# A change to a kernel

A Trainium2 kernel in Tile for eight cores. Each change is traced through the code before it is run; then its result is given, and at the end why.

## The inputs

From the reference program:

~~~python
kernel_name = 'mk_flamingo_gated_d1_seqx_r8_662c69'
~~~

The reference program's inputs, by name, type and shape, before any split over the cores:

~~~text
x: bfloat16 [16, 128, 256]
ctx_2048: bfloat16 [16, 128, 256]
g_xattn: bfloat16 [1]
g_ffn: bfloat16 [1]
L0_xattn_Wq: bfloat16 [256, 256]
L0_xattn_bq: bfloat16 [256]
L0_xattn_Wkv: bfloat16 [256, 512]
L0_xattn_bkv: bfloat16 [512]
L0_xattn_Wp: bfloat16 [256, 256]
L0_xattn_bp: bfloat16 [256]
L0_ffn_router_w: bfloat16 [32, 256]
L0_ffn_expert_bias: bfloat16 [32]
L0_ffn_gate_w: bfloat16 [32, 128, 256]
L0_ffn_up_w: bfloat16 [32, 128, 256]
L0_ffn_down_w: bfloat16 [32, 256, 128]
L0_ffn_shared_gate_w: bfloat16 [128, 256]
L0_ffn_shared_up_w: bfloat16 [128, 256]
L0_ffn_shared_down_w: bfloat16 [256, 128]
~~~

## The kernel

This version passes the check below.

~~~python
import math
import concourse.bass as bass
from concourse import mybir
from concourse.masks import make_identity
F32 = mybir.dt.float32
F16 = mybir.dt.float16
BF = mybir.dt.bfloat16
AF = mybir.ActivationFunctionType
ALU = mybir.AluOpType
AX = mybir.AxisListType
ALLC = ("core_a", "core_b", "hbm")
MAGIC = 12582912.0
LN255 = math.log(255.0)
LN255_HI = 5.5390625
GROUPS = [list(range(8))]
def input_shard_spec():
    return {
        "x": (ALLC, None, None),
        "ctx_2048": (ALLC, None, None),
        "L0_ffn_gate_w": (ALLC, None, None),
        "L0_ffn_up_w": (ALLC, None, None),
        "L0_ffn_down_w": (ALLC, None, None),
    }
def kernel(tc, ins, outs):
    nc = tc.nc
    V, S, G, T = nc.vector, nc.scalar, nc.gpsimd, nc.tensor
    out = outs[0]
    ins = {k: v[:] for k, v in ins.items()}
    with tc.sbuf_pool(name="cst", bufs=1) as cst, tc.sbuf_pool(name="wk", bufs=1) as wk:
        ms = tc.manual_schedule()
        ms.__enter__()
        pk_cm = tc.sbuf_pool(name="pk", bufs=1)
        pk = pk_cm.__enter__()
        ctx_sb = pk.tile([128, 2, 256], BF, name="ctx_sb")
        x_sb = cst.tile([128, 2, 256], BF, name="x_sb")
        wq = pk.tile([128, 2, 256], BF, name="wq")
        wkv = pk.tile([128, 2, 512], BF, name="wkv")
        wp = cst.tile([128, 4, 256], BF, name="wp")
        brow = cst.tile([1, 1024], BF, name="brow")
        gg = cst.tile([128, 2], BF, name="gg")
        rw = cst.tile([32, 256], BF, name="rw")
        eb = cst.tile([1, 32], BF, name="eb")
        wge = pk.tile([128, 5, 256], BF, name="wge")
        wue = pk.tile([128, 5, 256], BF, name="wue")
        wde = pk.tile([128, 5, 2, 128], BF, name="wde")
        nc.sync.dma_start(out=ctx_sb[:], in_=ins["ctx_2048"].rearrange("t p c -> p t c"))
        nc.scalar.dma_start(out=wkv[:], in_=ins["L0_xattn_Wkv"].rearrange("(k p) n -> p k n", p=128))
        nc.sync.dma_start(out=brow[0:1, 0:512], in_=ins["L0_xattn_bkv"][None, :])
        nc.scalar.dma_start(out=x_sb[:], in_=ins["x"].rearrange("t p c -> p t c"))
        nc.sync.dma_start(out=wq[:], in_=ins["L0_xattn_Wq"].rearrange("(k p) n -> p k n", p=128))
        nc.scalar.dma_start(out=wge[:, 0:4, :], in_=ins["L0_ffn_gate_w"].rearrange("e i d -> i e d"))
        nc.sync.dma_start(out=brow[0:1, 512:768], in_=ins["L0_xattn_bq"][None, :])
        nc.scalar.dma_start(out=wue[:, 0:4, :], in_=ins["L0_ffn_up_w"].rearrange("e i d -> i e d"))
        for e in range(4):
            nc.sync.dma_start(out=wde[:, e, :, :], in_=ins["L0_ffn_down_w"][e].rearrange("(b p) i -> p b i", p=128))
        nc.sync.dma_start(out=wge[:, 4, :], in_=ins["L0_ffn_shared_gate_w"])
        nc.sync.dma_start(out=wue[:, 4, :], in_=ins["L0_ffn_shared_up_w"])
        nc.sync.dma_start(out=wde[:, 4, :, :], in_=ins["L0_ffn_shared_down_w"].rearrange("(b p) i -> p b i", p=128))
        nc.sync.dma_start(out=rw[:], in_=ins["L0_ffn_router_w"])
        nc.sync.dma_start(out=eb[:], in_=ins["L0_ffn_expert_bias"][None, :])
        nc.sync.dma_start(out=gg[:, 0:1], in_=ins["g_xattn"][None, :].to_broadcast([128, 1]))
        nc.sync.dma_start(out=gg[:, 1:2], in_=ins["g_ffn"][None, :].to_broadcast([128, 1]))
        nc.sync.dma_start(out=brow[0:1, 768:1024], in_=ins["L0_xattn_bp"][None, :])
        idb = cst.tile([128, 128], BF, name="idb")
        idh = cst.tile([128, 128], F16, name="idh")
        make_identity(nc, idb[:])
        ones_b = cst.tile([128, 128], BF, name="ones_b")
        V.memset(ones_b[:], 1.0)
        ones_r = cst.tile([1, 256], BF, name="ones_r")
        V.memset(ones_r[:], 1.0)
        ones_f = cst.tile([128, 32], F32, name="ones_f")
        V.memset(ones_f[:], 1.0)
        neg1024 = cst.tile([128, 1], F16, name="neg1024")
        V.memset(neg1024[:], -1024.0)
        eps5 = cst.tile([128, 1], F32, name="eps5")
        V.memset(eps5[:], 1e-5)
        kstA = pk.tile([128, 2, 16, 32], F16, name="kstA")
        kstB = pk.tile([128, 2, 16, 32], F16, name="kstB")
        qst1 = pk.tile([128, 2, 16, 32], F16, name="qst1")
        qstA = pk.tile([128, 2, 16, 32], F16, name="qstA")
        qstB = cst.tile([128, 2, 16, 32], F16, name="qstB")
        wvp = pk.tile([128, 2, 16, 32], BF, name="wvp")
        bvp = pk.tile([1, 16, 32], BF, name="bvp")
        V.memset(kstB[:], 0.0)
        V.memset(kstB[:, :, :, 16:20], 1.0)
        G.memset(bvp[:], 0.0)
        G.memset(wvp[:], 0.0)
        V.memset(wp[:], 0.0)
        for j in range(4):
            nc.sync.dma_start(
                out=wp[32 * j : 32 * j + 16, :, :],
                in_=ins["L0_xattn_Wp"].rearrange("(g j d) n -> j d g n", g=4, j=4)[j],
            )
        ctxT = pk.tile([128, 2, 256], BF, name="ctxT")
        xT = pk.tile([128, 2, 256], BF, name="xT")
        vT = pk.tile([128, 4, 256], F32, name="vT")
        vd = pk.tile([128, 4, 256], F16, name="vd")
        vmine = cst.tile([128, 512], F16, name="vmine")
        vall = cst.tile([128, 8 * 512 + 16], F16, name="vall")
        vm1 = cst.tile([128, 4], F32, name="vm1")
        vm8 = cst.tile([128, 8, 4], F32, name="vm8")
        kmine = [cst.tile([128, 512], F16, name=f"kmine{g}") for g in range(4)]
        k0 = [cst.tile([128, 8, 256], F16, name=f"k0_{i}") for i in range(2)]
        kall = [None] + [cst.tile([128, 8, 512], F16, name=f"kall{g}") for g in range(1, 4)]
        def kpart(g, part):
            return k0[part][:] if g == 0 else kall[g][:, :, part * 256 : part * 256 + 256]
        qT1 = cst.tile([128, 4, 256], F16, name="qT1")
        qTA = cst.tile([128, 4, 256], F16, name="qTA")
        wmine = cst.tile([128, 4 * 768], BF, name="wmine")
        wsh = cst.tile([128, 768], BF, name="wsh")
        wall = cst.tile([128, 8, 4 * 768], BF, name="wall")
        rwT = cst.tile([128, 2, 32], BF, name="rwT")
        wsum = pk.tile([128, 512], F32, name="wsum")
        atH = cst.tile([128, 4, 256], F16, name="atH")
        atL = cst.tile([128, 4, 256], F16, name="atL")
        lsv = cst.tile([128, 4], F32, name="lsv")
        scq = cst.tile([128, 32], F32, name="scq")
        V.memset(vall[:, 4096:4112], 0.0)
        stats = wk.tile([128, 2, 6], F32, name="stats")
        mv = wk.tile([128, 2, 2], F32, name="mv")
        lnv = wk.tile([128, 2], F32, name="lnv")
        rstd = wk.tile([128, 2], F32, name="rstd")
        nmean = wk.tile([128, 2], F32, name="nmean")
        nmr = wk.tile([128, 2], F32, name="nmr")
        cvl = wk.tile([128, 4], F32, name="cvl")
        cv8 = wk.tile([128, 8, 4], F32, name="cv8")
        nmagic = wk.tile([128, 1], F32, name="nmagic")
        tg = cst.tile([128, 2], F32, name="tg")
        vmx = wk.tile([128, 4], F32, name="vmx")
        vrs = wk.tile([128, 4], F32, name="vrs")
        magic = wk.tile([128, 1], F32, name="magic")
        y_sb = [cst.tile([128, 256], BF, name=f"y_sb{t}") for t in range(2)]
        y_all = [cst.tile([128, 8, 256], BF, name=f"y_all{t}") for t in range(2)]
        x2 = [cst.tile([128, 256], F32, name=f"x2_{t}") for t in range(2)]
        hT = [cst.tile([128, 2, 128], F16, name=f"hT{t}") for t in range(2)]
        ebb = cst.tile([128, 32], F32, name="ebb")
        mhalf = cst.tile([128, 1], F32, name="mhalf")
        pbc = [cst.tile([128, 32, 128], F16, name=f"pbc{t}") for t in range(2)]
        pdr = [tc.dram_tile([32, 128], F16, name=f"pdr{t}") for t in range(2)]
        coll = tc.collective(
            replica_groups=GROUPS,
            shared_outs=[vm8[:], cv8[:], vall[:, 0:4096], wall[:]] + [k_[:] for k_ in k0 + kall[1:]] + [y_[:] for y_ in y_all],
            sems=11,
        )
        cc = coll.__enter__()
        def th(t):
            return t.rearrange("p t h d -> p (t h) d")
        def bc16(sc):
            return sc.unsqueeze(2).to_broadcast([128, 32, 16])
        pa_cm = tc.psum_pool(name="pa", bufs=1)
        pa = pa_cm.__enter__()
        def bank(shape, dtype):
            return pa.tile(shape, dtype, name="st", bufs=4)
        def s1_bank(shape, dtype):
            return pa.tile(shape, dtype, name="s1", bufs=3)
        G.tensor_copy(wvp[:, :, :, 0:16], wkv[:, :, 256:512].rearrange("p k (h d) -> p k h d", d=16))
        G.tensor_copy(bvp[0:1, :, 0:16], brow[0:1, 256:512].rearrange("p (h d) -> p h d", d=16))
        S.preload_act_table_set("natural_log_exp_and_others")
        pt = bank([128, 2, 256], BF)
        for k in range(2):
            for t in range(2):
                T.transpose(pt[:, k, t * 128 : t * 128 + 128], ctx_sb[:, t, k * 128 : k * 128 + 128], idb[:])
        V.tensor_copy(ctxT[:], pt[:])
        psk = bank([128, 2, 256], F32)
        for t in range(2):
            for k in range(2):
                T.matmul(psk[:, t, :], ctxT[:, k, t * 128 : t * 128 + 128], wkv[:, k, 0:256], start=(k == 0), stop=False)
            T.matmul(psk[:, t, :], ones_r[0:1, 0:128], brow[0:1, 0:256], start=False, stop=True)
        V.tensor_copy(idh[:], idb[:])
        for t in range(2):
            V.bn_stats(stats[:, t, :], x_sb[:, t, :])
            V.bn_aggr(mv[:, t, :], stats[:, t, :])
        V.tensor_scalar(nmean[:], mv[:, :, 0], -1.0, None, op0=ALU.mult)
        S.activation(lnv[:], mv[:, :, 1], AF.Ln, bias=eps5[:], scale=1.0)
        S.activation(rstd[:], lnv[:], AF.Exp, scale=-0.5)
        ptx = bank([128, 2, 256], BF)
        for k in range(2):
            for t in range(2):
                T.transpose(ptx[:, k, t * 128 : t * 128 + 128], x_sb[:, t, k * 128 : k * 128 + 128], idb[:])
        S.copy(xT[:], ptx[:])
        psw = bank([128, 512], F32)
        for k in range(2):
            T.matmul(psw[:, 0:256], ones_b[:], wq[:, k, :], start=(k == 0), stop=(k == 1))
        T.matmul(psw[:, 256:512], ones_r[0:1, 0:128], brow[0:1, 512:768], start=True, stop=True)
        S.copy(wsum[:], psw[:])
        qc = pk.tile([128, 2, 256], F32, name="qc")
        G.tensor_tensor(nmr[:], nmean[:], rstd[:], op=ALU.mult)
        for t in range(2):
            G.tensor_scalar(qc[:, t, :], wsum[:, 0:256], nmr[:, t : t + 1], 0.0, op0=ALU.mult, op1=ALU.add)
            G.tensor_tensor(qc[:, t, :], qc[:, t, :], wsum[:, 256:512], op=ALU.add)
        psq = bank([128, 2, 256], F32)
        for t in range(2):
            for k in range(2):
                T.matmul(psq[:, t, :], xT[:, k, t * 128 : t * 128 + 128], wq[:, k, :], start=(k == 0), stop=(k == 1))
        psv = [bank([128, 2, 256], F32) for _ in range(2)]
        for g in range(4):
            wv = [wvp[:, k, 4 * g : 4 * g + 4, :].rearrange("p h d -> p (h d)") for k in range(2)]
            for k in range(2):
                T.matmul(psv[g // 2][:, g % 2, :], wv[k], ctxT[:, k, :], start=(k == 0), stop=False)
            T.matmul(
                psv[g // 2][:, g % 2, :],
                bvp[0:1, 4 * g : 4 * g + 4, :].rearrange("p h d -> p (h d)"),
                ones_r[0:1, :],
                start=False,
                stop=True,
            )
        def w_prep(e, mk):
            pw = mk([128, 768], BF)
            for b in range(2):
                T.transpose(pw[:, b * 128 : b * 128 + 128], wge[:, e, b * 128 : b * 128 + 128], idb[:])
                T.transpose(pw[:, 256 + b * 128 : 384 + b * 128], wue[:, e, b * 128 : b * 128 + 128], idb[:])
                T.transpose(pw[:, 512 + b * 128 : 640 + b * 128], wde[:, e, b, :], idb[:])
            dst = wmine[:, e * 768 : e * 768 + 768] if e < 4 else wsh[:]
            S.copy(dst, pw[:])
        def quant_rows(src, tag):
            am = pk.tile([128, 32], F32, name="am" + tag)
            sc = pk.tile([128, 32], F32, name="sc" + tag)
            rs = pk.tile([128, 32], F32, name="rs" + tag)
            t1 = pk.tile([128, 32, 16], F32, name="t1" + tag)
            s3 = src.rearrange("p t (h d) -> p (t h) d", d=16)
            V.tensor_reduce(am[:], s3, op=ALU.max, axis=AX.X, apply_absolute_value=True)
            V.tensor_scalar(sc[:], am[:], 1.0 / 127.0, 1e-8, op0=ALU.mult, op1=ALU.max)
            V.reciprocal(rs[:], sc[:])
            V.tensor_tensor(t1[:], s3, bc16(rs[:]), op=ALU.mult)
            V.tensor_scalar(t1[:], t1[:], MAGIC, MAGIC, op0=ALU.add, op1=ALU.subtract)
            return t1, sc
        t1k, sck = quant_rows(psk[:], "k")
        kd = pk.tile([128, 32, 16], F32, name="kd")
        V.tensor_tensor(kd[:], t1k[:], bc16(sck[:]), op=ALU.mult)
        S.copy(th(kstA[:])[:, :, 0:16], kd[:])
        G.tensor_copy(th(kstB[:])[:, :, 0:16], kd[:])
        qf = pk.tile([128, 2, 256], F32, name="qf")
        def q_bias(t):
            V.scalar_tensor_tensor(qf[:, t, :], psq[:, t, :], rstd[:, t : t + 1], qc[:, t, :], op0=ALU.mult, op1=ALU.add)
        q_bias(0)
        V.tensor_tensor(th(kstA[:])[:, :, 16:32], kd[:], th(kstA[:])[:, :, 0:16], op=ALU.subtract)
        q_bias(1)
        G.memset(qstB[:], 0.0)
        G.memset(qstB[:, :, :, 18], LN255_HI)
        G.memset(qstB[:, :, :, 19], LN255 - LN255_HI)
        G.memset(magic[:], MAGIC)
        G.memset(nmagic[:], -MAGIC)
        def k_piece(g):
            ptk = s1_bank([128, 512], F16) if g == 0 else bank([128, 512], F16)
            for i, st in enumerate((kstA, kstB)):
                for t in range(2):
                    T.transpose(
                        ptk[:, i * 256 + t * 128 : i * 256 + t * 128 + 128],
                        st[:, t, 4 * g : 4 * g + 4, :].rearrange("p h d -> p (h d)"),
                        idh[:],
                    )
            if g == 0:
                for i in range(2):
                    S.copy(kmine[0][:, 256 * i : 256 * i + 256], ptk[:, 256 * i : 256 * i + 256])
                    cc.remote_dma_broadcast_einops(
                        k0[i][:], kmine[0][:, 256 * i : 256 * i + 256], remote_sem=cc.sems[(1, 10)[i]], repeat="R p f -> S p R f"
                    )
                return
            S.copy(kmine[g][:], ptk[:])
            cc.remote_dma_broadcast_einops(kall[g][:], kmine[g][:], remote_sem=cc.sems[1 + g], repeat="R p f -> S p R f")
        k_piece(0)
        w_prep(0, s1_bank)
        t1q, sq_ = quant_rows(qf[:], "q")
        S.copy(th(qst1[:])[:, :, 0:16], t1q[:])
        V.tensor_copy(th(qst1[:])[:, :, 16:32], t1q[:])
        V.tensor_scalar(scq[:], sq_[:], 0.25, None, op0=ALU.mult)
        for j in range(2):
            V.tensor_reduce(vm1[:, 2 * j : 2 * j + 2], psv[j][:], op=ALU.max, axis=AX.X, apply_absolute_value=True)
        cc.remote_dma_broadcast_einops(vm8[:], vm1[:], remote_sem=cc.sems[0], repeat="R p f -> S p R f")
        qd = pk.tile([128, 32, 16], F32, name="qd")
        G.tensor_tensor(qd[:], t1q[:], bc16(scq[:]), op=ALU.mult)
        def q_transposes(st, dst):
            for g0, g1 in ((0, 1), (1, 4)):
                ptq = (s1_bank if g0 == 0 and st is qst1 else bank)([128, (g1 - g0) * 256], F16)
                for g in range(g0, g1):
                    for t in range(2):
                        T.transpose(
                            ptq[:, (g - g0) * 256 + t * 128 : (g - g0) * 256 + t * 128 + 128],
                            st[:, t, 4 * g : 4 * g + 4, :].rearrange("p h d -> p (h d)"),
                            idh[:],
                        )
                S.copy(dst[:, g0:g1, :].rearrange("p g t -> p (g t)"), ptq[:])
        q_transposes(qst1, qT1)
        k_piece(1)
        for j in range(2):
            S.copy(vT[:, 2 * j : 2 * j + 2, :], psv[j][:])
        def q_rest1():
            for h_ in range(2):
                S.copy(th(qstA[:])[:, :, 16 * h_ : 16 * h_ + 16], qd[:])
            G.tensor_tensor(th(qstB[:])[:, :, 0:16], qd[:], th(qstA[:])[:, :, 0:16], op=ALU.subtract)
        def q_rest2():
            q_transposes(qstA, qTA)
        def v_scale():
            cc.wait_inc(cc.sems[0], 16, acquire=[vm8[:]])
            V.tensor_reduce(vmx[:], vm8[:].rearrange("p r c -> p c r"), op=ALU.max, axis=AX.X)
            V.tensor_scalar(vmx[:], vmx[:], 1.0 / 127.0, 1e-8, op0=ALU.mult, op1=ALU.max)
            V.reciprocal(vrs[:], vmx[:])
            for g in range(4):
                G.tensor_scalar(vT[:, g, :], vT[:, g, :], vrs[:, g : g + 1], MAGIC, op0=ALU.mult, op1=ALU.add)
        def v_acc():
            for g in range(4):
                S.activation(vd[:, g, :], vT[:, g, :], AF.Identity, bias=nmagic[:], accum_out=cvl[:, g : g + 1])
            S.activation(lsv[:], vmx[:], AF.Ln)
        def v_send():
            ptv = bank([128, 2, 4, 4, 32], F16)
            for t in range(2):
                for g in range(4):
                    T.transpose(ptv[:, t, g].rearrange("p h d -> p (h d)"), vd[:, g, t * 128 : t * 128 + 128], idh[:])
            S.copy(
                vmine[:].rearrange("p (a d) -> p a d", d=16), ptv[:].rearrange("p t g h d -> p (t g h) d")[:, :, 0:16]
            )
            cc.remote_dma_broadcast_einops(
                vall[:, 0:4096].rearrange("p (r f) -> p r f", r=8), vmine[:], remote_sem=cc.sems[5], repeat="R p f -> S p R f"
            )
            cc.remote_dma_broadcast_einops(cv8[:], cvl[:], remote_sem=cc.sems[9], repeat="R p f -> S p R f")
        def w_send():
            cc.remote_dma_broadcast_einops(wall[:], wmine[:], remote_sem=cc.sems[6], repeat="R p f -> S p R f")
            prw = bank([128, 2, 32], BF)
            for k in range(2):
                T.transpose(prw[:, k, :], rw[:, k * 128 : k * 128 + 128], idb[0:32, 0:32])
            S.copy(rwT[:], prw[:])
        def gates1():
            G.tensor_scalar(tg[:], gg[:], -2.0, 80.0, op0=ALU.mult, op1=ALU.min)
        def gates2():
            S.activation(tg[:], tg[:], AF.Exp)
        def gates3():
            G.tensor_scalar(tg[:], tg[:], 1.0, 1.0, op0=ALU.mult, op1=ALU.add)
        def gates4():
            V.reciprocal(tg[:], tg[:])
            G.tensor_scalar(tg[:], tg[:], 2.0, -1.0, op0=ALU.mult, op1=ALU.add)
        cv = wk.tile([128, 4], F32, name="cv")
        qms, reds, accs, ers = {}, {}, {}, {}
        blocks = [(t, g) for t in range(2) for g in range(4)]
        units = [(t, g, qu, hl) for t, g in blocks for qu in range(4) for hl in range(4)]
        def s1_mm(u):
            t, g, qu, hl = units[u]
            rows = slice(32 * hl, 32 * hl + 32)
            ps = s1_bank([128, 512], F32)
            T.matmul(
                ps[:],
                qT1[rows, g, t * 128 : t * 128 + 128],
                kpart(g, 0)[rows, 2 * qu : 2 * qu + 2, :],
                start=True,
                stop=True,
                tile_position=(32 * hl, 0),
            )
            return ps
        def s1_red(u, ps):
            t, g, qu, hl = units[u]
            if u % 16 == 0:
                reds[t, g] = wk.tile([128, 4, 4], F32, name="red", bufs=2)
            V.tensor_reduce(reds[t, g][:, hl, qu : qu + 1], ps[:], op=ALU.max, axis=AX.X)
            if u % 16 == 15:
                nm = wk.tile([128, 4], F32, name="nm", bufs=2)
                V.tensor_reduce(nm[:], reds[t, g][:], op=ALU.max, axis=AX.X, negate=True)
                hs = slice(4 * g, 4 * g + 4)
                G.tensor_tensor(nm[:], nm[:], scq[:, t * 16 + 4 * g : t * 16 + 4 * g + 4], op=ALU.mult)
                G.tensor_copy(qstB[:, t, hs, 16], nm[:])
                G.tensor_tensor(qstB[:, t, hs, 17], nm[:], qstB[:, t, hs, 16], op=ALU.subtract)
                pend.append((t, g))
        pend = []
        def qm_flush():
            while pend:
                t, g = pend.pop(0)
                qms[t, g] = wk.tile([128, 128], F16, name="qm", bufs=3)
                ptm = bank([128, 128], F16)
                T.transpose(ptm[:], qstB[:, t, 4 * g : 4 * g + 4, :].rearrange("p h d -> p (h d)"), idh[:])
                S.copy(qms[t, g][:], ptm[:])
        def cv_fin():
            cc.wait_inc(cc.sems[9], 16, acquire=[cv8[:]])
            V.tensor_reduce(cv[:], cv8[:].rearrange("p r c -> p c r"), op=ALU.add, axis=AX.X)
            V.tensor_scalar(cv[:], cv[:], -1024.0, None, op0=ALU.mult)
        later, act_q = [], []
        acc = pa.tile([128, 256], F32, name="acc")
        def pv(t, g, q4, part):
            e, r = ers[t, g, q4]
            for kk in (2 * part, 2 * part + 1):
                kt = q4 * 4 + kk
                for hl in range(4):
                    v0 = kt * 256 + 16 * (4 * g + hl)
                    T.matmul(
                        acc[32 * hl : 32 * hl + 32, 0:128],
                        vall[:, v0 : v0 + 32],
                        r[:, hl, kk * 128 : kk * 128 + 128],
                        start=(kt == 0),
                        stop=(kt == 15),
                        tile_position=(0, 32 * hl),
                        skip_group_check=True,
                    )
            for kk in ((0,), (1, 2, 3))[part]:
                kt = q4 * 4 + kk
                for hl in range(4):
                    T.matmul(
                        acc[32 * hl : 32 * hl + 32, 128:256],
                        ones_f[:],
                        e[:, hl, kk * 128 : kk * 128 + 128],
                        start=False,
                        stop=(kt == 15),
                        tile_position=(0, 32 * hl),
                        skip_group_check=True,
                    )
            if q4 == 3 and part == 1:
                ls = ab.tile([128, 128], F32, name="ls", bufs=2)
                rc = ab.tile([128, 128], F32, name="rc", bufs=2)
                ov = ab.tile([128, 128], F32, name="ov", bufs=2)
                tq = slice(t * 128, t * 128 + 128)
                if (t, g) == (1, 3):
                    S.activation(ls[:], acc[:, 128:256], AF.Ln)
                    S.activation(rc[:], ls[:], AF.Exp, scale=-1.0, bias=lsv[:, g : g + 1])
                    V.scalar_tensor_tensor(ov[:], acc[:, 0:128], cv[:, g : g + 1], rc[:], op0=ALU.add, op1=ALU.mult)
                    V.tensor_copy(atH[:, g, tq], ov[:])
                    V.tensor_tensor(atL[:, g, tq], ov[:], atH[:, g, tq], op=ALU.subtract)
                    return
                asb = ab.tile([128, 256], F32, name="asb", bufs=2)
                S.copy(asb[:], acc[:])
                act_q.append(lambda: S.activation(ls[:], asb[:, 128:256], AF.Ln))
                act_q.append(lambda: S.activation(ov[:], asb[:, 0:128], AF.Identity, bias=cv[:, g : g + 1]))
                def last():
                    S.activation(rc[:], ls[:], AF.Exp, scale=-1.0, bias=lsv[:, g : g + 1])
                    later.append(lambda E: E.tensor_tensor(ov[:], ov[:], rc[:], op=ALU.mult))
                    later.append(lambda E: E.tensor_copy(atH[:, g, tq], ov[:]))
                    later.append(lambda E: E.tensor_tensor(atL[:, g, tq], ov[:], atH[:, g, tq], op=ALU.subtract))
                act_q.append(last)
        def mid_hops(t, mbank):
            P = {}
            if t == 0:
                G.memset(mhalf[:], -0.5)
            tq = slice(t * 128, t * 128 + 128)
            def wtile(shape, dtype, name):
                P[name] = wk.tile(shape, dtype, name=name + str(t))
                return P[name]
            def h0():
                pso = mbank([128, 256], F32)
                P["pso"] = pso
                for g in range(4):
                    T.matmul(pso[:], atH[:, g, tq], wp[:, g, :], start=(g == 0), stop=False)
                    T.matmul(pso[:], atL[:, g, tq], wp[:, g, :], start=False, stop=False)
                T.matmul(pso[:], ones_r[0:1, 0:128], brow[0:1, 768:1024], start=False, stop=True)
                if t == 0:
                    pbe = mbank([128, 32], F32)
                    T.matmul(pbe[:], ones_r[0:1, 0:128], eb[:], start=True, stop=True)
                    V.tensor_copy(ebb[:], pbe[:])
            def h1():
                st2 = wtile([128, 6], F32, "st2")
                mv2 = wtile([128, 2], F32, "mv2")
                rs2 = wtile([128, 1], F32, "rs2")
                hf = wtile([128, 256], F32, "hf")
                hh = wtile([128, 256], F16, "hh")
                hl_ = wtile([128, 256], F16, "hl_")
                V.bn_stats(st2[:], x2[t][:])
                V.bn_aggr(mv2[:], st2[:])
                S.activation(rs2[:], mv2[:, 1:2], AF.Ln, bias=eps5[:])
                S.activation(rs2[:], rs2[:], AF.Exp, scale=-0.5)
            def h1b():
                rs2, mv2, hf, hh, hl_ = (P[n_] for n_ in ("rs2", "mv2", "hf", "hh", "hl_"))
                V.tensor_scalar(hf[:], x2[t][:], mv2[:, 0:1], rs2[:], op0=ALU.subtract, op1=ALU.mult)
                V.tensor_copy(hh[:], hf[:])
                V.tensor_tensor(hl_[:], hf[:], hh[:], op=ALU.subtract)
            def h2():
                ph = mbank([128, 2, 2, 128], F16)
                hTl = wtile([128, 2, 128], F16, "hTl")
                for j, src in enumerate((P["hh"], P["hl_"])):
                    for k in range(2):
                        T.transpose(ph[:, j, k, :], src[:, k * 128 : k * 128 + 128], idh[:])
                S.copy(hT[t][:], ph[:, 0])
                S.copy(hTl[:], ph[:, 1])
            def h3():
                psl = mbank([128, 32], F32)
                P["psl"] = psl
                for j, src in enumerate((hT[t], P["hTl"])):
                    for k in range(2):
                        T.matmul(psl[:], src[:, k, :], rwT[:, k, :], start=(j == 0 and k == 0), stop=(j == 1 and k == 1))
                if t == 0:
                    P["psl"] = wtile([128, 32], F32, "lg")
                    V.tensor_copy(P["psl"][:], psl[:])
            def h4():
                ab_ = wtile([128, 32], F32, "ab_")
                ey = wtile([128, 32], F32, "ey")
                S.activation(ab_[:], P["psl"][:], AF.Abs)
                S.activation(ey[:], ab_[:], AF.Exp, scale=-1.0)
            def h5():
                w1 = wtile([128, 32], F32, "w1")
                w2 = wtile([128, 32], F32, "w2")
                sp = wtile([128, 32], F32, "sp")
                V.tensor_scalar(w1[:], P["ey"][:], 1.0, None, op0=ALU.add)
                V.scalar_tensor_tensor(w2[:], w1[:], 1.0, P["ey"][:], op0=ALU.subtract, op1=ALU.subtract)
                V.scalar_tensor_tensor(w2[:], P["psl"][:], 0.0, w2[:], op0=ALU.max, op1=ALU.subtract)
                S.activation(sp[:], w1[:], AF.Ln)
            def h6():
                sp, w2 = P["sp"], P["w2"]
                sco = wtile([128, 32], F32, "sco")
                V.tensor_tensor(sp[:], sp[:], w2[:], op=ALU.add)
                V.tensor_scalar(sp[:], sp[:], 1e-37, None, op0=ALU.max)
                S.activation(sp[:], sp[:], AF.Ln)
                S.activation(sco[:], sp[:], AF.Exp, scale=0.5)
                if t == 1:
                    S.preload_act_table_set("silu_and_others")
            def h6b():
                sco = P["sco"]
                sel_s = wtile([128, 32], F32, "sel_s")
                top = wtile([128, 8], F32, "top")
                pr = wtile([128, 32], F32, "pr")
                ssum = wtile([128, 1], F32, "ssum")
                srec = wtile([128, 1], F32, "srec")
                prh = wtile([128, 32], F16, "prh")
                V.tensor_tensor(sel_s[:], sco[:], ebb[:], op=ALU.add)
                V.max(top[:], sel_s[:])
                V.scalar_tensor_tensor(pr[:], sel_s[:], top[:, 3:4], sco[:], op0=ALU.is_ge, op1=ALU.mult, accum_out=ssum[:])
                V.tensor_scalar(ssum[:], ssum[:], 1e-20, None, op0=ALU.add)
                V.reciprocal(srec[:], ssum[:])
                V.tensor_scalar(prh[:], pr[:], srec[:], None, op0=ALU.mult)
            def h7():
                ppt = mbank([32, 128], F16)
                pT = wtile([32, 128], F16, "pT")
                T.transpose(ppt[:], P["prh"][:], idh[:])
                V.tensor_copy(pT[:], ppt[:])
                nc.sync.dma_start(out=pdr[t][:, :], in_=pT[:])
                nc.sync.dma_start(
                    out=pbc[t][:].rearrange("p e k -> p (e k)"),
                    in_=pdr[t][:, :].rearrange("e k -> (e k)")[None, :].to_broadcast([128, 32 * 128]),
                )
            def h0x():
                V.scalar_tensor_tensor(x2[t][:], P["pso"][:], tg[:, 0:1], x_sb[:, t, :], op0=ALU.mult, op1=ALU.add)
            return [h0, h0x, h1, h1b, h2, h3, h4, h5, h6, h6b, h7]
        cc.wait_inc(cc.sems[1], 16, acquire=[k0[0][:]])
        LEAD = 20
        extra = {
            0: q_rest1, 1: lambda: k_piece(2), 2: gates1, 3: v_scale, 4: lambda: w_prep(1, bank), 6: q_rest2,
            8: v_acc, 9: lambda: w_prep(2, bank), 10: lambda: k_piece(3), 11: lambda: w_prep(3, bank), 13: v_send,
            14: gates2, 15: gates3, 16: lambda: w_prep(4, bank), 17: gates4, 18: w_send,
        }
        nxt = [s1_mm(0), s1_mm(1)]
        for u in range(LEAD):
            if u == 14:
                cc.wait_inc(cc.sems[2], 16, acquire=[kall[1][:]])
            if u + 2 < LEAD:
                nxt.append(s1_mm(u + 2))
            s1_red(u, nxt.pop(0))
            if u in extra:
                extra[u]()
            if u == 18:
                cc.wait_inc(cc.sems[10], 16, acquire=[k0[1][:]])
        cc.wait_inc(cc.sems[5], 16, acquire=[vall[:, 0:4096]])
        pk_cm.__exit__(None, None, None)
        egroups = [list(range(i, i + 4)) for i in range(0, 32, 4)] + [[32]]
        items = [(t, eg) for t in range(2) for eg in egroups]
        NI = len(items)
        cs = {}
        def wsl(e):
            return wsh[:] if e == 32 else wall[:, e // 4, (e % 4) * 768 : (e % 4) * 768 + 768]
        def ffn_mm(k, views):
            t, eg = items[k]
            for j, e in enumerate(eg):
                w = wsl(e)
                for part in range(2):
                    for kk in range(2):
                        T.matmul(
                            views[j][:, part * 128 : part * 128 + 128],
                            w[:, part * 256 + kk * 128 : part * 256 + kk * 128 + 128],
                            hT[t][:, kk, :],
                            start=(kk == 0),
                            stop=(kk == 1),
                        )
        eus = {}
        def early_mm(k, mk):
            eus[k] = [mk([128, 2, 256], F32) for _ in range(2)]
            ffn_mm(k, [eus[k][j // 2][:, j % 2, :] for j in range(4)])
            c = wk.tile([128, 4, 256], F16, name=f"ce{k}")
            cs[k] = (c[:, :, 0:128], c[:, :, 128:256], False, c)
        def early_copy(k):
            c = cs[k][3]
            for q_ in range(2):
                S.copy(c[:, 2 * q_ : 2 * q_ + 2], eus[k][q_][:])
        def early_trim(k):
            c = cs[k][3]
            V.tensor_scalar(c[:], c[:], 7.0, -7.0, op0=ALU.min, op1=ALU.max)
        def early_clip(k, q_):
            V.tensor_scalar(cs[k][3][:, 2 * q_ : 2 * q_ + 2], eus[k][q_][:], 7.0, -7.0, op0=ALU.min, op1=ALU.max)
        with tc.sbuf_pool(name="ab", bufs=1) as ab:
            steps = [(t, g, q4) for t, g in blocks for q4 in range(4)]
            LAG = 2
            uu = LEAD
            qm_flush()
            hops0 = mid_hops(0, bank)
            mid_at = {27: (0, 1, 2), 28: (3,), 29: (4,), 30: (5, 6, 7), 31: (8, 9)}
            for i in range(32 + LAG):
                s1p = []
                def one_unit():
                    u = uu + len(s1p)
                    if u < len(units):
                        s1p.append((u, s1_mm(u)))
                if i in (2, 6):
                    cc.wait_inc(cc.sems[4 if i == 6 else 3], 16, acquire=[kall[3 if i == 6 else 2][:]])
                if i < 32:
                    t, g, q4 = steps[i]
                    e = ab.tile([128, 4, 512], F32, name="e", bufs=3)
                    r = ab.tile([128, 4, 512], F16, name="r", bufs=4)
                    ers[t, g, q4] = (e, r)
                    pst = {hl: bank([128, 512], F32) for hl in (2, 3, 0, 1)}
                    def st_mm(hl, kk, part):
                        rows = slice(32 * hl, 32 * hl + 32)
                        kt = q4 * 4 + kk
                        c0 = (kt % 2) * 128
                        rhs = qTA[rows, g, t * 128 : t * 128 + 128] if part == 0 else qms[t, g][rows, :]
                        T.matmul(
                            pst[hl][:, kk * 128 : kk * 128 + 128],
                            kpart(g, part)[rows, kt // 2, c0 : c0 + 128],
                            rhs,
                            start=(part == 0 and kk == 0),
                            stop=(part == 1),
                            tile_position=(32 * hl, 0),
                            skip_group_check=True,
                        )
                    a_, b_ = (2, 3), (0, 1)
                    one_unit()
                    for kk in range(4):
                        for hl in a_:
                            st_mm(hl, kk, 0)
                        if kk == 0:
                            one_unit()
                    for kk in range(4):
                        for hl in a_:
                            st_mm(hl, kk, 1)
                        for hl in b_:
                            st_mm(hl, kk, 0)
                    for hl in a_:
                        S.activation(e[:, hl, :], pst[hl][:], AF.Exp)
                    if i >= LAG:
                        pv(*steps[i - LAG], 0)
                    one_unit()
                    for kk in range(4):
                        for hl in b_:
                            st_mm(hl, kk, 1)
                    one_unit()
                    for hl in b_:
                        S.activation(e[:, hl, :], pst[hl][:], AF.Exp)
                    if act_q and i % 4 != 3:
                        act_q.pop(0)()
                    E = V if i >= 28 else G
                    G.tensor_scalar(r[:, 2:4], e[:, 2:4], 1.0, 1024.0, op0=ALU.mult, op1=ALU.add)
                    if later:
                        later.pop(0)(E)
                    (V if i == 31 else G).tensor_scalar(r[:, 0:2], e[:, 0:2], 1.0, 1024.0, op0=ALU.mult, op1=ALU.add)
                    if later:
                        later.pop(0)(E)
                for u, ps in s1p:
                    s1_red(u, ps)
                uu += len(s1p)
                if i == 2:
                    cv_fin()
                if i == 32:
                    cc.wait_inc(cc.sems[6], 16, acquire=[wall[:]])
                if i >= LAG:
                    if i >= 32:
                        pv(*steps[i - LAG], 0)
                    pv(*steps[i - LAG], 1)
                if i % 4 == 3:
                    qm_flush()
                    if act_q and i < 32:
                        act_q.pop(0)()
                if i in mid_at:
                    for h_ in mid_at[i]:
                        hops0[h_]()
                if i == 31:
                    while act_q:
                        act_q.pop(0)()
                    while later:
                        later.pop(0)(V)
            H = mid_hops(1, lambda *a: psrc[0](*a))
            psrc = [s1_bank]
            early_mm(0, bank)
            hops0[10]()
            H[0]()
            early_clip(0, 0)
            early_clip(0, 1)
            early_mm(1, bank)
            H[1]()
            H[2]()
            early_copy(1)
            H[3]()
            early_trim(1)
            early_mm(2, s1_bank)
            early_copy(2)
            H[4]()
            early_trim(2)
            assert not act_q and not later
        pa_cm.__exit__(None, None, None)
        with tc.psum_pool(name="pf", bufs=1) as pf, tc.sbuf_pool(name="fb", bufs=1) as fb:
            def mbank(shape, dtype):
                return pf.tile(shape, dtype, name="m", bufs=2)
            gus = {}
            def up(k):
                gus[k] = pf.tile([128, 4, 256], F32, name="gu", bufs=3)
                ffn_mm(k, [gus[k][:, j, :] for j in range(4)])
            def clip(k):
                n = len(items[k][1])
                c = fb.tile([128, 4, 256], F16, name="c", bufs=12)
                V.tensor_scalar(c[:, 0:n], gus[k][:, 0:n], 7.0, -7.0, op0=ALU.min, op1=ALU.max)
                cs[k] = (c[:, :, 0:128], c[:, :, 128:256], False)
            def clip_a(k):
                n = len(items[k][1])
                c = fb.tile([128, 4, 256], F16, name="c", bufs=12)
                S.copy(c[:, 0:n], gus[k][:, 0:n])
                V.tensor_scalar(c[:, 0:n], c[:, 0:n], 7.0, -7.0, op0=ALU.min, op1=ALU.max)
                cs[k] = (c[:, :, 0:128], c[:, :, 128:256], False)
            a1s, as_, ss, ys = {}, {}, {}, {}
            def silu(k):
                n = len(items[k][1])
                cg, cu, flip = cs[k][0:3]
                ss[k] = fb.tile([128, 4, 128], F16, name="s", bufs=4)
                S.activation(ss[k][:, 0:n], cg[:, 0:n], AF.Silu)
            def prod(k, eng):
                n = len(items[k][1])
                a1s[k] = fb.tile([128, 4, 128], F16, name="a1", bufs=6)
                eng.tensor_tensor(a1s[k][:, 0:n], ss.pop(k)[:, 0:n], cs.pop(k)[1][:, 0:n], op=ALU.mult)
            def mul(k):
                t, eg = items[k]
                if eg[0] == 32:
                    as_[k] = a1s.pop(k)
                    return
                as_[k] = fb.tile([128, 4, 128], F16, name="a", bufs=3)
                V.tensor_tensor(as_[k][:], a1s.pop(k)[:], pbc[t][:, eg[0] : eg[0] + 4, :], op=ALU.mult)
            def down(k):
                t, eg = items[k]
                for j, e in enumerate(eg):
                    if t not in ys:
                        ys[t] = mbank([128, 256], F32)
                    T.matmul(ys[t][:], as_[k][:, j, :], wsl(e)[:, 512:768], start=(e == 0), stop=(e == 32))
                del as_[k]
                if eg[0] == 32:
                    V.scalar_tensor_tensor(y_sb[t][:], ys[t][:], tg[:, 1:2], x2[t][:], op0=ALU.mult, op1=ALU.add)
                    cc.remote_dma_broadcast_einops(
                        y_all[t][:], y_sb[t][:], remote_sem=cc.sems[7 + t], repeat="R p f -> S p R f"
                    )
                    cc.wait_inc(cc.sems[7 + t], 16, acquire=[y_all[t][:]])
                    nc.sync.dma_start(
                        out=out.rearrange("(r t) p c -> p r t c", t=2)[:, :, t, :],
                        in_=y_all[t][:],
                    )
            psrc[0] = mbank
            up(3)
            H[5]()
            H[6]()
            clip(3)
            H[7]()
            up(4)
            clip_a(4)
            H[8]()
            up(5)
            clip(5)
            H[9]()
            up(6)
            clip_a(6)
            up(7)
            clip(7)
            on_act = {9, 10, 11, 12, 13, 14, 15}
            up_at = [0, 0, 1, 2, 4, 5, 7, 8, 10, 11]
            on_dve = {2, 5, 8, 11, 13, 15, 17}
            for j in range(NI + 5):
                if j < NI:
                    silu(j)
                if 0 <= j - 3 < NI:
                    mul(j - 3)
                if j < NI and j not in on_dve:
                    prod(j, G)
                if 0 <= j - 1 < NI and j - 1 in on_dve:
                    prod(j - 1, V)
                for k in [8 + i_ for i_, a_ in enumerate(up_at) if a_ == j]:
                    up(k)
                    if k in on_act:
                        clip_a(k)
                    else:
                        clip(k)
                    if k == 8:
                        H[10]()
                if 0 <= j - 4 < NI:
                    down(j - 4)
        coll.__exit__(None, None, None)
        ms.__exit__(None, None, None)
~~~

## The check

Each version is built for the chip and then run in the instruction-level simulator with its race detector on. The run must end, and the outputs must be finite and agree with the reference within bounds. A version can fail by a data race, a semaphore race, a deadlock, NaN or inf, wrong values, a read of memory that it has not written, or a refusal by the build. The simulator fills memory that was never written with NaN and refuses most reads of bytes that still belong to an earlier tile. Tile gives a tile its slot at its first write; tiles of one tag take their slots in the order in which the code first writes them, while other ready work may be reordered; a deadlock over slots is found when the kernel is built. The race detector takes semaphore waits and drains, with what follows from them, as order. Queue order serves between TensorE's matmuls and transposes, except in the row-tile case below; on another engine it does not order a compute instruction's write after an earlier compute instruction's read, whatever the distance. It also counts as data races, when nothing orders them, two engines on one PSUM bank and 32-partition quadrant, reads included; two matmuls from different row tiles of one tiling mode into one bank and quadrant; and two Pool instructions in which different Q7 cores both read or both write the same 16 partitions, the cores being counted from each operand's start partition. A wait on an engine's compute instruction covers its earlier compute instructions. Most reads of SBUF or PSUM bytes last written under another tensor's name are refused, padding included.

## Change 1, to the kernel above

~~~diff
--- before.py
+++ after.py
@@ -565,7 +565,7 @@
         def early_mm(k, mk):
             eus[k] = [mk([128, 2, 256], F32) for _ in range(2)]
             ffn_mm(k, [eus[k][j // 2][:, j % 2, :] for j in range(4)])
-            c = wk.tile([128, 4, 256], F16, name=f"ce{k}")
+            c = kall[1 + k // 4][:, 2 * (k % 4) : 2 * (k % 4) + 2, :].rearrange("p r (a c) -> p (r a) c", a=2)
             cs[k] = (c[:, :, 0:128], c[:, :, 128:256], False, c)
         def early_copy(k):
             c = cs[k][3]
@@ -582,7 +582,7 @@
             uu = LEAD
             qm_flush()
             hops0 = mid_hops(0, bank)
-            mid_at = {27: (0, 1, 2), 28: (3,), 29: (4,), 30: (5, 6, 7), 31: (8, 9)}
+            mid_at = {25: (0, 1), 26: (2,), 27: (3,), 28: (4,), 29: (5, 6), 30: (7, 8), 31: (9,), 32: (10,)}
             for i in range(32 + LAG):
                 s1p = []
                 def one_unit():
@@ -634,8 +634,9 @@
                     one_unit()
                     for hl in b_:
                         S.activation(e[:, hl, :], pst[hl][:], AF.Exp)
-                    if act_q and i % 4 != 3:
-                        act_q.pop(0)()
+                    for _ in range(2 if i == 30 else 1):
+                        if act_q and i % 4 != 3:
+                            act_q.pop(0)()
                     E = V if i >= 28 else G
                     G.tensor_scalar(r[:, 2:4], e[:, 2:4], 1.0, 1024.0, op0=ALU.mult, op1=ALU.add)
                     if later:
@@ -665,24 +666,24 @@
                     while act_q:
                         act_q.pop(0)()
                     while later:
-                        later.pop(0)(V)
+                        later.pop(0)(G)
+                if 29 <= i < 32:
+                    early_mm(i - 29, s1_bank)
+                    for q_ in range(2):
+                        early_clip(i - 29, q_)
             H = mid_hops(1, lambda *a: psrc[0](*a))
             psrc = [s1_bank]
-            early_mm(0, bank)
-            hops0[10]()
+            early_mm(3, bank)
             H[0]()
-            early_clip(0, 0)
-            early_clip(0, 1)
-            early_mm(1, bank)
+            early_copy(3)
+            early_mm(4, bank)
             H[1]()
             H[2]()
-            early_copy(1)
+            early_clip(4, 0)
             H[3]()
-            early_trim(1)
-            early_mm(2, s1_bank)
-            early_copy(2)
+            early_clip(4, 1)
+            early_trim(3)
             H[4]()
-            early_trim(2)
             assert not act_q and not later
         pa_cm.__exit__(None, None, None)
         with tc.psum_pool(name="pf", bufs=1) as pf, tc.sbuf_pool(name="fb", bufs=1) as fb:
@@ -738,24 +739,20 @@
                         in_=y_all[t][:],
                     )
             psrc[0] = mbank
-            up(3)
+            up(5)
             H[5]()
             H[6]()
-            clip(3)
+            clip(5)
             H[7]()
-            up(4)
-            clip_a(4)
-            H[8]()
-            up(5)
-            clip(5)
-            H[9]()
             up(6)
             clip_a(6)
+            H[8]()
             up(7)
             clip(7)
-            on_act = {9, 10, 11, 12, 13, 14, 15}
+            H[9]()
+            on_act = {9, 10, 11, 12, 13, 14}
             up_at = [0, 0, 1, 2, 4, 5, 7, 8, 10, 11]
-            on_dve = {2, 5, 8, 11, 13, 15, 17}
+            on_dve = {1, 3, 5, 7, 9, 11, 12, 13, 14, 15, 16, 17}
             for j in range(NI + 5):
                 if j < NI:
                     silu(j)
~~~

### Trace

1. The diff, hunk by hunk.
   - `early_mm`: `c` stops being a new `wk` tile and becomes a view of `kall[1 + k // 4]`, rows `2*(k%4)` to `2*(k%4)+1`.
   - `mid_at`: the token-tile-0 hops start at trip 25 instead of 27, and hop 10 (`h7`) joins at trip 32.
   - `act_q`: trip 30 may pop twice.
   - The trip-31 drain of `later` moves from V to G. New code at trips 29, 30 and 31 runs `early_mm(i - 29, s1_bank)` and two `early_clip` calls, touching tag `s1`, `hT[0]`, `wall` and `kall[1]`.
   - After the loop, items 3 and 4 are done on tag `st` instead of items 0, 1 and 2.
   - Tail: `up` and `clip` start at item 5, and `on_act` and `on_dve` change.

2. Shape and lifetime of the `kall` view. `kall[g]` is [128, 8, 512] F16. Two rows give [128, 2, 512], and `(a c)` with a=2 gives [128, 4, 256] at unit step, the same shape as the old tile. Item 0 takes `kall[1]` rows 0:2, item 1 rows 2:4, item 2 rows 4:6, item 3 rows 6:8, item 4 `kall[2]` rows 0:2.
   Is K still needed there? `blocks` puts (1,1) at steps 20 to 23 and (1,2) at steps 24 to 27, so `st_mm` last reads `kall[1]` at trip 23 and `kall[2]` at trip 27. Stage 1 starts from unit 20 and takes four units a trip, so 20 + 4·27 = 128 and the last unit is issued at trip 26. The first clip into `kall[1]` is at trip 29, and `early_copy(3)` and `early_clip(4, …)` come after the loop. The matmul reads are traced, so Tile orders the V and S writes behind them. The remote writes into these tiles were met by the waits on `sems[2]` and, at trip 2, `sems[3]`. The name stays `kall1` or `kall2`. This closes.

3. Hops against attention results. `h0` at trip 25 reads `atH` and `atL` for t=0, all four g. The last block, (0,3), covers steps 12 to 15, and its `pv(..., 1)` runs at trip 17, pushing three closures. Trip 18 pops the Ln, trip 19 pops the Identity through the `i % 4 == 3` branch, and trip 20 pops `last`, whose three `later` entries go at trips 20, 20 and 21. So the values are traced as written before trip 25.
   Hop indices: 25 is `h0` and `h0x`, 26 `h1`, 27 `h1b`, 28 `h2`, 29 `h3` and `h4`, 30 `h5` and `h6`, 31 `h6b`, 32 `h7`. `hT[0]` is therefore written at trip 28, before the first `early_mm` at trip 29. `psl` for t=0 is copied to `lg` in SBUF inside `h3`, so no `st` bank is held across trips.

4. Banks for the early matmuls. Each `mk([128, 2, 256], F32)` is 2048 bytes, one bank. Tag `s1` has three slots and no unit uses them after trip 26. Trip 29 takes two, and both are read by `early_clip` in the same trip. Trip 30 takes the third and the first again, and the freeing reader is already issued. No slot cycle appears.

5. The weights. `ffn_mm(k, …)` takes `w = wsl(e)`, which for e < 32 is `wall[:, e // 4, …]`. Item 0 reads e = 0 to 3, that is `wall[:, 0, …]`; item 1 reads `wall[:, 1, …]`; item 2 reads `wall[:, 2, …]`. Who writes those bytes? Only `cc.remote_dma_broadcast_einops(wall[:], wmine[:], remote_sem=cc.sems[6], …)` in `w_send`, run on every core at unit 18.
   Where is that arrival awaited? The only such line is `if i == 32: cc.wait_inc(cc.sems[6], 16, acquire=[wall[:]])`. No hunk touches it, and it lies between the hunk at the exponentials and the hunk at the drain. Formerly every `early_mm` stood after the loop, behind it. Now `early_mm(0)` is written at trip 29, `early_mm(1)` at trip 30 and `early_mm(2)` at trip 31, all before the wait.

6. Does another wait order the arrival? The waits met by trip 29 are `sems[0]`, `sems[1]`, `sems[10]`, `sems[2]`, `sems[5]`, `sems[3]`, `sems[9]` and `sems[4]`. They belong to transfers issued before `w_send`: the broadcast into `vm8`, `k_piece` up to extra 10, and `v_send` at 13. `wall` is at 18, the last send before `y_sb`. An earlier transfer's semaphore says nothing about a later one. The Trainium skill's DMA page states that DMAs through the same engine are not ordered on completion, and that only the full completion increment shows the data has landed.
   Could `wmine` give a local order? `wall[:, 0]` holds another core's contribution on seven of the eight cores, and on the core itself it still arrives by the broadcast. Could the copy of `hT[0]` order it? That depends on attention and LayerNorm, not on `wall`. Nothing orders the incoming write against the matmul reads.

7. What the run shows. `w_send` is issued before the main loop, and some thirty trips of exponentials pass before trip 29, so the bytes have probably landed and the numbers would probably be right. If a peer were late, the read would meet unwritten bytes and NaN. The unordered pair of remote DMA write and TensorE read exists on every schedule, because no wait stands between them.

8. Remaining places. The closures of block (1,2) are pushed at trip 29. Trip 30 pops Ln and Identity. Trip 31 pops `last` at its end, and the drain runs its three entries on G, all SBUF operands, elementwise on the same partitions, so legal for Pool. `act_q` and `later` are empty at the assertion, since block (1,3) returns early.
   After the loop, `early_mm(3, bank)` and `early_mm(4, bank)` take four `st` banks, while `H[0]` and `H[4]` use `s1`. `early_trim(3)` follows `early_copy(3)` on the same view under traced dependencies.
   In the tail, items 0 to 4 have `cs` entries from the early path, 5 to 7 from the new calls, and 8 to 17 from `up_at`, so none is missing. `prod` on V for item 17 runs at j=18, and `mul(17)` at j=20. `s` with four slots and `a1` with six suffice for a lag of at most one and four trips.

9. Does the late wait create a hang or a semaphore race? The wait on `sems[6]` is still met by the same increments, and its acquire can at most wait for the earlier matmuls, which do not depend on it. Neither arises.

10. Weighing. The `kall` reuse, the hop timing and the pools all close. The fault met first is at trip 29: TensorE reads `wall` three trips ahead of the only wait for its arrival. A stale or unwritten read is possible only if the transfer is slow, while the unordered access is certain. The forecast is a data race between the weight broadcast and the early FFN matmuls.

Verdict before the run: it fails with a data race (chance of passing: 4 in 100).

### Result

The version failed with a data race.

~~~text
concourse.bass_interp.WorkerRaceCondition: Worker process crashed during simulation: 1 (exit code 1), 2 (exit code 1), 3 (exit code 1), 4 (exit code 1), 5 (exit code 1), 6 (exit code 1), 7 (exit code 1), 8 (exit code 1)
Worker 1 raised bass_rust.RaceCondition: Multi-core race on wall_190: prior op issued by core 0, current op issued by core 0 (detected on core 0)
READ(wall_190) without proper synchronization with prior op WRITE(wall_190) that updates collective_6_88 to 12, but this READ only waited on collective_6_88 >= 0.
Prior Instruction I-531 :  PL RemoteDMABroadcastHostgenTriggerAnt wait:S[DMAHOSTGEN1_88]>=32 out=[dt.bfloat16@wall_190_set:[[24576, 128], [1, 24576]]] in=[dt.bfloat16@wmine_188_set:[[3072, 128], [1, 3072]]] contiguous_bytes=6144 remote_sem=107 remote_sem_name=collective_6_88 local_sem_update=SyncUpdate(sync_type='semaphore', id=125, ant_name='DMAHOSTGEN1_88', update_mode='sem-add-imm', update_value=16, update_reg=None) src_stride_d=0 src_stride_i=262144 src_stride_j=0 dst_stride_s=6144 dst_stride_i=262144 dst_stride_j=0 dim_i=128 dim_j=1 dst_shared=False cce=0 cce_dtype=0 replica_group_size=8  [cut]
Current Instruction I-6442 :  PE Ldweights wait:S[DMAHOSTGEN1_88]>=48 in=[dt.bfloat16@wall_190_set:[[24576, 128], [1, 128]]] tile_size=(128, 128) tile_position=(0, 0)  layer=timed_kernel
Prior Instruction Traceback:
File "kernel.py", line 540, in kernel
extra[u]()
File "kernel.py", line 317, in w_send
cc.remote_dma_broadcast_einops(wall[:], wmine[:], remote_sem=cc.sems[6], repeat="R p f -> S p R f")
~~~

## Trying a fix

Step 5 already found this fault. The message's READ of wall_190 by PE Ldweights I-6442 counted collective_6_88 >= 0 against broadcast I-531 from w_send, because the wait on sems[6] is declared at trip 32, behind early_mm(0) to early_mm(2). The declaration has to precede trip 29's early_mm(0), which covers all three.

~~~diff
--- before.py
+++ after.py
@@ -650,5 +650,5 @@
                 if i == 2:
                     cv_fin()
-                if i == 32:
+                if i == 29:
                     cc.wait_inc(cc.sems[6], 16, acquire=[wall[:]])
                 if i >= LAG:
~~~

At trip 29 the declaration stands before early_mm(0), so every read of wall waits for the full 16. It executes nothing itself; TensorE waits only at its first read, and every core sends wall at unit 18 without needing these matmuls, so no cycle arises. The count, the single announcement and the space stay as they were. The remaining risk is a fault hidden so far, in the kall views, the s1 slots or the tail; each closes on the code. Chance of passing: 89 in 100.

The patched version passed the check.

The pass confirms that a declaration of `sems[6]` ahead of `early_mm(0)` orders the early reads of `wall`; the patched version was not run on a chip. The patch cures the fault and keeps every early matmul. If a peer's slice is late, TensorE now waits inside the loop, which can hold back the matmuls queued behind. The head of `if 29 <= i < 32:`, for its first trip, would have served too.

## Why change 1 failed

The rule: `cc.wait_inc`, as used here, only declares a count, and of this core's accesses of its `acquire=` buffers only those written after it wait. In the passing kernel each `early_mm` call stood after the loop, hence after the declaration.

The Trainium skill's DMA page says that only the full count shows landed data. On a chip a late peer would leave TensorE to read whatever bytes lay in its slice of `wall`; the long lead makes that unlikely (not run).

The trace in hindsight. Steps 5 and 6 decided it, and both hold.

Step 7 is false in "no wait stands between them": I-6442 carries `DMAHOSTGEN1_88>=48`, a wait on the semaphore that I-531 raises as its local update. What is missing is a wait on the arrival count.

Step 9 is false in "its acquire can at most wait for the earlier matmuls": the call executes nothing and makes later accesses of `wall` wait for 16. Its finding of no hang still holds.

The patched version differs from the failing one only in the place of the declaration, so its pass settles for the simulator the `kall` reuse, hop timing, pool slots and tail of steps 2, 3, 4 and 8. Step 7's guess that the bytes have probably landed by trip 29 stays open.

To carry over. When a change moves reads of a remotely written buffer earlier in the program, check that the `cc.wait_inc` naming that buffer in `acquire=` is still written before the first of those reads.
